# A change to a kernel

A Trainium2 kernel in raw Bass. Each change is traced through the code before it is run; then its result is given, and at the end why.

## The inputs

From the reference program:

~~~python
kernel_name = 'mk_prb_d2_jaxref_r4_2d12f4'
~~~

The reference program's inputs, by name, type and shape:

~~~text
L0_attn_x: float32 [1, 2048, 512]
L0_attn_Wqkv: float32 [512, 1536]
L0_attn_bqkv: float32 [1536]
L0_attn_Wo: float32 [512, 512]
L0_attn_bo: float32 [512]
L0_ffn_Wg: float32 [2, 512]
L0_ffn_W0a: float32 [1024, 512]
L0_ffn_b0a: float32 [1024]
L0_ffn_W0b: float32 [512, 1024]
L0_ffn_b0b: float32 [512]
L0_ffn_W1a: float32 [1024, 512]
L0_ffn_b1a: float32 [1024]
L0_ffn_W1b: float32 [512, 1024]
L0_ffn_b1b: float32 [512]
L1_attn_log_decay: float32 [16]
L1_attn_Wq: float32 [512, 512]
L1_attn_Wk: float32 [512, 512]
L1_attn_Wv: float32 [512, 512]
L1_attn_Wo: float32 [512, 512]
L1_attn_Wg1: float32 [512, 32]
L1_attn_Wg2: float32 [32, 512]
L1_attn_norm_w: float32 [512]
L1_ffn_w1: float32 [1408, 512]
L1_ffn_w2: float32 [1408, 512]
L1_ffn_w3: float32 [512, 1408]
~~~

## The kernel

This version passes the check below. Parts that the changes do not touch are left out, as marked.

~~~python
from contextlib import ExitStack
import numpy as np
import concourse.bass as bass
from concourse import mybir
F32 = mybir.dt.float32
F32R = mybir.dt.float32r
BF16 = mybir.dt.bfloat16
U32, I32 = mybir.dt.uint32, mybir.dt.int32
ALU = mybir.AluOpType
ACT = mybir.ActivationFunctionType
AX = mybir.AxisListType
P = 128
# ... lines 13 to 16 left out
NCH = T // CH
# ... lines 18 to 20 left out
TT = CH // P
# ... lines 22 to 42 left out
    def sem(self, name):
        self.sems.append(self.nc.alloc_semaphore(f"{self.name}_{name}"))
        return self.sems[-1]
# ... lines 46 to 49 left out
        self.eng, self.sem, self.base, self.n = eng, sem, base, 0
# ... lines 51 to 67 left out
def rows_of(ap, c):
    return ap[c * CH:(c + 1) * CH, :].rearrange("(t p) d -> p t d", p=P)
class WeightSplit:
    def __init__(self, st, width, pieces, depth=4, stage=None):
# ... lines 72 to 100 left out
    def wait(self, pe, n=None):
        pe.wait_ge(self.lo_done, len(self.pieces) if n is None else n)
class Quantizer:
    WIDTH = GH // 2
    PIECES = D * GH // P // WIDTH
    def __init__(self, st, weights):
# ... lines 107 to 113 left out
        self.cut, self.made, self.stored = st.sem("q_cut"), st.sem("q_made"), st.sem("q_stored")
    def run(self, pool):
# ... lines 116 to 124 left out
        def add(acc, x):
            step(pool.tensor_tensor(acc, acc, x, ALU.add))
        def fold(buf, n):
            while n > 1:
                add(buf[:, 0:n // 2], buf[:, n - n // 2:n])
# ... lines 130 to 135 left out
        for j, (w_d, q_d, sums_d) in enumerate(self.weights):
            load(w_d, 0)
            load(w_d, 1)
            for k in range(self.PIECES):
# ... lines 140 to 142 left out
                else:
                    magnitude(self.raw[k % 2][:], self.raw[k % 2][:])
                    add(self.below[:], self.raw[k % 2][:])
# ... lines 146 to 156 left out
            for i, half in enumerate((0.5, -0.5)):
                pool.tensor_scalar(self.thr[:, i:i + 1], self.total[:, 0:1], 1.0 / (D * GH), 1e-8, ALU.mult, ALU.add
# ... lines 159 to 163 left out
            for k in range(self.PIECES):
# ... lines 165 to 173 left out
                if n:
                    pool.wait_ge(self.stored, n * 16)
                pool.tensor_tensor(self.out[:], self.above[:], self.below[:], ALU.subtract).then_inc(self.made, 1)
                pool.wait_ge(self.made, n + 1)
                pool.dma_start(pieces_of(q_d)[k], self.out[:].bitcast(F32)).then_inc(self.stored, 16)
                if k + 2 < self.PIECES:
                    load(w_d, k + 2)
        pool.wait_ge(self.stored, len(self.weights) * self.PIECES * 16)
# ... lines 182 to 188 left out
def newton_step(dve, chain, out, tmp, var, eps):
    chain.link(dve.tensor_tensor(tmp, out, out, ALU.mult))
    chain.link(dve.scalar_tensor_tensor(out=tmp, in0=var, scalar=eps, in1=tmp, op0=ALU.add, op1=ALU.mult))
    chain.link(dve.tensor_scalar(tmp, tmp, -0.5, 1.5, ALU.mult, ALU.add))
    chain.link(dve.tensor_tensor(out, out, tmp, ALU.mult))
class TokenNorm:
    LINKS = 5
    def __init__(self, st, x, xh, xl, ident, turned_out, eps, raw=None):
# ... lines 197 to 205 left out
    def stats(self, dve, c, arrived):
        for t in range(TT):
            arrived(t)
# ... lines 209 to 253 left out
def load_queries(eng, q, p, t, qh_d, ql_d, aq_d, arrived):
    rows = slice(p * 2 * HD, (p + 1) * 2 * HD)
    for b, q_d in enumerate((qh_d, ql_d, qh_d)):
        eng.dma_start(q[b * HD:(b + 1) * HD, :, t].bitcast(F32),
                      q_d[rows, t].rearrange("(h f) t -> f h t", h=2)).then_inc(arrived, 16)
    eng.dma_start(q[QROWS:SROWS, :, t].bitcast(F32),
                  aq_d[p * 8:p * 8 + 8, t].rearrange("(h r) t -> r h t", h=2)).then_inc(arrived, 16)
def load_keys(eng, k, p, t, kh_d, kl_d, ak_d, arrived):
    rows = slice(p * 2 * HD, (p + 1) * 2 * HD)
    for b, k_d in enumerate((kh_d, kh_d, kl_d)):
        eng.dma_start(k[b * HD:(b + 1) * HD, :, t].bitcast(F32),
                      k_d[rows, t].rearrange("(h f) t -> f h t", h=2)).then_inc(arrived, 16)
    eng.dma_start(k[QROWS:KROWS, :, t].bitcast(F32),
                  ak_d[p * 12:p * 12 + 12, t].rearrange("(h r) t -> r h t", h=2)).then_inc(arrived, 16)
LOADS = 4
def normed_qkv_stage(nc, early, w_d, bqk_d, bv_d, x_d, cst_d, wg_d, diff, xn_d, qh_d, ql_d, kh_d, kl_d, v_d, alibi):
    NQK, NP = 2 * KT, 2 * KT + TT
    STATS_AT, ROOT_AT, NORM_AT, GATES_AT, TURN_AT, HIGH_AT, LOW_AT = 0, 1, 2, 4, 5, 6, 7
    with Stage(nc, "qkv") as st:
        wh, wl = st.sb("wh", [P, KT, 3 * D], F32R), st.sb("wl", [P, KT, 3 * D], F32R)
        thirds = [(slice(j * D, (j + 1) * D), k) for j in range(3) for k in range(KT)]
# ... lines 275 to 281 left out
        wg_in, wg_ready, gated = st.sem("wg_in"), st.sem("wg_ready"), st.sem("gated")
# ... lines 283 to 291 left out
        x_in = [st.sem(f"x_in{i}") for i in range(2)]
# ... lines 293 to 301 left out
        def _(sp):
            def load_x(c):
                if c >= 2:
                    sp.wait_ge(norm.turned, (c - 1) * KT)
                    sp.wait_ge(gated, (c - 1) * TT)
                    sp.wait_ge(xn_stored[c % 2], 16)
                sp.dma_start(x[c % 2][:], rows_of(x_d, c)).then_inc(x_in[c % 2], 16)
            for t in range(TT):
                sp.dma_start(x[0][:, t, :], rows_of(x_d, 0)[:, t, :]).then_inc(first_in[t], 16)
# ... lines 311 to 315 left out
            for c in range(NCH):
                sp.wait_ge(norm.normed, (c + 1) * TT)
                sp.dma_start(rows_of(xn_d, c), x[c % 2][:]).then_inc(xn_stored[c % 2], 16)
                if c + 2 < NCH:
                    load_x(c + 2)
                for m in range(NQK):
                    sp.wait_ge(lo_ready, c * NQK + m + 1)
                    f = slice(m % KT * P, (m % KT + 1) * P)
# ... lines 324 to 329 left out
                t = slice(c * CH, (c + 1) * CH)
# ... lines 331 to 333 left out
                sp.dma_start(rows_of(v_d, c), vb[:]).then_inc(v_stored, 16)
# ... lines 335 to 339 left out
        def _(pe):
            pe.wait_ge(ident_in, 16)
            norm.turn(pe, 0)
            for c in range(NCH):
                pe.wait_ge(norm.xl_ready, (c + 1) * KT)
                for m in range(NP):
# ... lines 346 to 350 left out
                    for k in range(KT):
                        edge = (k == 0, k == KT - 1)
                        if m < NQK:
                            s = slice(m * P, (m + 1) * P)
                            last = three_passes(pe, acc[:, m % 4, :], wh[:, k, s], wl[:, k, s],
                                                xh[c % 2][:, k, :], xl[c % 2][:, k, :], *edge)
                        else:
                            s = slice((m - NQK) * P, (m - NQK + 1) * P)
# ... lines 359 to 393 left out
        def _(dve):
            def first_tile(t):
                dve.wait_ge(first_in[t], 16)
            def chunk_in(c):
                return lambda t: dve.wait_ge(x_in[c % 2], ((c + 1) // 2) * 16) if t == 0 else None
# ... lines 399 to 402 left out
            def gates(c):
                for t in range(TT):
                    n = c * TT + t
                    dve.wait_ge(norm.normed, n + 1)
                    if n:
                        dve.wait_ge(gated, n)
                    dve.tensor_tensor_reduce(out=product[:], in0=x[c % 2][:, t, :], in1=wg[:, 0, :], scale=1.0, scalar=0.0,
                                             op0=ALU.mult, op1=ALU.add, accum_out=diff[:, n:n + 1]).then_inc(gated, 1)
# ... lines 411 to 423 left out
            for c in range(NCH):
                for m in range(NP):
                    dve.wait_ge(made, c * NP + m + 1)
                    if m < NQK:
# ... lines 428 to 430 left out
                        dve.tensor_scalar(full[:, m % 4, :], acc[:, m % 4, :], bqk[:, m:m + 1],
                                          float(HD) ** -0.5 if m < KT else 1.0,
                                          ALU.add, ALU.mult).then_inc(taken, 1)
                        if m:
                            low(n - 1)
                    else:
# ... lines 437 to 441 left out
                        dve.tensor_tensor(vb[:, t, :], acc[:, m % 4, :], bv[:], ALU.add).then_inc(taken, 1)
# ... lines 443 to 491 left out
class ScoreRing:
    def __init__(self):
        self.order = [("unit", v) for v in range(FIRST_LEAD)]
        for g in range(NPAIR * NS):
            self.order.append(("score", g))
            self.order += [("unit", v) for v in range(units_ahead(g), units_ahead(g + 1))]
        self.banks, self.freed, user = {}, {}, {}
        for i, product in enumerate(self.order):
# ... lines 500 to 503 left out
        self.age = {product: i for i, product in enumerate(self.order)}
# ... lines 505 to 508 left out
    def parts(self, ring, product):
        low, high = self.banks[product]
        if high == low + 1:
            return [(slice(0, 2), ring[:, low:high + 1, :])]
        return [(slice(h, h + 1), ring[:, b:b + 1, :]) for h, b in enumerate((low, high))]
# ... lines 514 to 518 left out
class Router:
# ... lines 520 to 540 left out
    def count(self, dve):
# ... lines 542 to 546 left out
        for i in range(self.PARTS - 1):
            shift = 2 ** i
            chain.link(dve.tensor_tensor(self.counts[:, i + 1, pad:], self.counts[:, i, pad:],
                                         self.counts[:, i, pad - shift:pad + QT - shift], ALU.add))
# ... lines 551 to 562 left out
    def places(self, dve):
# ... lines 564 to 568 left out
        chain.link(dve.tensor_scalar(rt.f1[:], rt.f0[:], -1.0, 1.0, ALU.mult, ALU.add))
        chain.link(dve.tensor_copy(rt.expert[:], rt.f1[:]))
        chain.link(dve.tensor_reduce(self.base, rt.f0[:], AX.X, ALU.add))
        chain.link(dve.tensor_scalar(self.base, self.base, float(P), None, ALU.mult))
        chain.link(dve.tensor_tensor(self.place, self.token, rank, ALU.subtract))
        chain.link(dve.tensor_scalar(self.place, self.place, self.base, None, ALU.add))
        chain.link(dve.tensor_tensor(rank, rank, self.place, ALU.subtract))
        chain.link(dve.tensor_scalar(rank, rank, -1.0, None, ALU.add))
        chain.link(dve.tensor_tensor(rank, rank, first, ALU.mult))
        chain.link(dve.tensor_tensor(self.place, self.place, rank, ALU.add))
# ... lines 579 to 591 left out
def attention_stage(nc, early, aq_d, ak_d, qh_d, ql_d, kh_d, kl_d, v_d, rows_d, att_d, sum_d, rt, route_d, w, ahead, ternary):
    with Stage(nc, "att") as st:
# ... lines 594 to 613 left out
        copied, stored = st.sem("copied"), [st.sem(f"stored{i}") for i in range(2)]
# ... lines 615 to 621 left out
        def v_cols(h):
            return slice(h * 2 * HD, (h + 1) * 2 * HD)
# ... lines 624 to 644 left out
        def _(sp):
# ... lines 646 to 649 left out
            first, late, whole = slice(0, T - CH), slice(T - CH, T), slice(0, T)
            def store(p, c):
                n = p * NCH + c
                sp.wait_ge(copied, n + 1)
                for h in range(2):
                    o, s = (HD, 0) if h == 0 else (2 * HD, 3 * HD)
                    sp.dma_start(att_d[(p * 2 + h) * HD:(p * 2 + h + 1) * HD, c * CH:(c + 1) * CH],
                                 att[o:o + HD, c % 2, :]).then_inc(stored[c % 2], 16)
                    sp.dma_start(sum_d[p * 2 + h:p * 2 + h + 1, c * CH:(c + 1) * CH], att[s:s + 1, c % 2, :]
                                 ).then_inc(stored[c % 2], 16)
# ... lines 660 to 753 left out
        def _(act):
            def copy_out(p, c):
                n = p * NCH + c
                act.wait_ge(summed, p * NS + CHUNK_END[c])
                if n >= 2:
                    act.wait_ge(stored[c % 2], n // 2 * 64)
# ... lines 760 to 784 left out
            for i in range(2):
                act.wait_ge(stored[i], NN // 2 * 64)
        @block.vector
        def _(dve):
            def over_heads(table, hs):
                return table.rearrange("p (a c) -> p a c", a=1).to_broadcast([P, hs.stop - hs.start, P])
            def take(v):
# ... lines 792 to 794 left out
                if masked_by_vector(v):
                    for hs, banks in rg.parts(ring, ("unit", v)):
                        block = banks[:, :, width - P:width]
                        last = dve.tensor_tensor(block, block, over_heads(neg_q32, hs), ALU.add)
# ... lines 799 to 803 left out
            def mask(g):
                off, _ = main_span(*MAIN[g % NS])
                for i, h in enumerate(rg.heads(("score", g))):
                    block = ring[:, rg.banks["score", g][h], off:off + P]
                    dve.wait_ge(scored, 2 * g + i + 1)
                    dve.tensor_tensor(block, block, neg_k, ALU.add).then_inc(masked, 1)
# ... lines 810 to 828 left out
            router.count(dve)
            dve.wait_ge(turned_set, 1)
            last_units = {last_unit_of(n): n for n in range(NN)}
            for kind, n in rg.order:
                if kind == "score" and on_diagonal(n):
                    mask(n)
                if kind == "unit":
# ... lines 836 to 871 left out
class ExpertWeights:
    def __init__(self, st, early, up_d, down_d, wo_d):
# ... lines 874 to 876 left out
        def pieces(e):
            up = [(up_d[e][k * P:(k + 1) * P, :], slice(k * FH, (k + 1) * FH)) for k in range(KT)]
            down = [(down_d[e][f * P:(f + 1) * P, :], slice(f * D, (f + 1) * D)) for f in range(FT)]
# ... lines 880 to 885 left out
def projection_stage(nc, w, rt, xg, spread_d, xn_d, x_d, att_d, sum_d, out_d):
# ... lines 887 to 889 left out
    HALVES = [slice(0, KT // 2), slice(KT // 2, KT)]
    with Stage(nc, "proj") as st:
# ... lines 892 to 898 left out
        at_in, x_in = ([st.sem(f"{n}{i}") for i in range(2)] for n in ("at_in", "x_in"))
# ... lines 900 to 902 left out
        made, added, stored = st.sem("made"), st.sem("added"), [st.sem(f"stored{i}") for i in range(2)]
# ... lines 904 to 911 left out
        def _(sp):
# ... lines 913 to 916 left out
            def load_rows(n):
                if n >= 2:
                    sp.wait_ge(stored[n % 2], n // 2 * 16)
                sp.dma_start(y_half(n), half_rows(x_d, n)).then_inc(x_in[n % 2], 16)
# ... lines 921 to 927 left out
            for n in range(NHC):
# ... lines 929 to 931 left out
                sp.dma_start(half_rows(out_d, n), y_half(n)).then_inc(stored[n % 2], 16)
                if n + 2 < NHC:
                    load_rows(n + 2)
            for i in range(2):
                sp.wait_ge(stored[i], NHC // 2 * 16)
        @block.tensor
        def _(pe):
            def widen(n):
                c, s = n // 2, slice(n % 2 * HC, (n % 2 + 1) * HC)
                heads = slice(c * QUAD, c * QUAD + NH)
# ... lines 942 to 951 left out
            for n in range(NHC):
                for t in range(PER):
# ... lines 954 to 956 left out
                    s = slice(t * P, (t + 1) * P)
# ... lines 958 to 985 left out
        def _(dve):
# ... lines 987 to 1003 left out
            for n in range(NHC):
# ... lines 1005 to 1007 left out
                dve.wait_ge(x_in[n % 2], (n // 2 + 1) * 16)
                for t in range(PER):
                    i = n * PER + t
                    dve.wait_ge(made, i + 1)
                    dve.tensor_tensor(y[:, i % 4, :], y[:, i % 4, :], acc[:, i % 4, :], ALU.add).then_inc(added, 1)
# ... lines 1013 to 1022 left out
def experts_stage(nc, w, rt, xg, ident, ba_d, bb_d, bo_d, xn_d, x1a_d, x1_d):
    HT = FT // 2
    with Stage(nc, "moe") as st:
# ... lines 1026 to 1034 left out
        gathered, fetched, stored = ([st.sem(f"{n}{i}") for i in range(k)]
                                     for n, k in (("gathered", 2), ("fetched", 3), ("stored", 3)))
# ... lines 1037 to 1138 left out
        def _(dve):
# ... lines 1140 to 1142 left out
            def select(j):
                if j:
                    dve.wait_ge(z_ready, 2 * j)
                dve.scalar_tensor_tensor(out=bsel[:].rearrange("p a n -> p (a n)"), in0=ba[:, 0, :], scalar=rt.f0[:, j:j + 1],
                                         in1=ba[:, 1, :], op0=ALU.mult, op1=ALU.add).then_inc(selected, 1)
            def z_half(j, half):
# ... lines 1149 to 1153 left out
                dve.tensor_tensor(z[:, half, :], up[:, half, :], bsel[:, half, :], ALU.add).then_inc(z_ready, 1)
            def mix(j, half):
                dve.wait_ge(gelued, 2 * j + half + 1)
                dve.wait_ge(relued, 2 * j + half + 1)
                dve.scalar_tensor_tensor(out=g[:, half, :], in0=g[:, half, :], scalar=rt.f0[:, j:j + 1],
                                         in1=r[:, half, :], op0=ALU.mult, op1=ALU.add).then_inc(mixed, 1)
# ... lines 1160 to 1162 left out
            def down_bias(j):
                if j:
                    dve.wait_ge(based, j)
                dve.scalar_tensor_tensor(out=bdn[:], in0=bb[:, 0, :], scalar=rt.f0[:, j:j + 1],
                                         in1=bb[:, 1, :], op0=ALU.mult, op1=ALU.add).then_inc(bdn_ready, 1)
            def finish(j):
                dve.wait_ge(downed, j + 1)
                dve.wait_ge(based, j + 1)
                dve.tensor_tensor(y[j % 3][:], y[j % 3][:], down[:, j % 2, :], ALU.add).then_inc(added, 1)
# ... lines 1172 to 1199 left out
        def _(pool):
# ... lines 1201 to 1203 left out
            def fetch_rows(j):
                if j >= 3:
                    pool.wait_ge(stored[j % 3], j // 3 * 16)
# ... lines 1207 to 1212 left out
            def base(j):
                pool.wait_ge(bdn_ready, j + 1)
                pool.wait_ge(fetched[j % 3], (j // 3 + 1) * 16)
                pool.tensor_tensor(y[j % 3][:], y[j % 3][:], bdn[:], ALU.add).then_inc(based, 1)
            def put(j):
                pool.wait_ge(added, j + 1)
                pool.indirect_dma_start(x1_d, bass.IndirectOffsetOnAxis(ap=rt.idx[:, j:j + 1], axis=0),
                                        y[j % 3][:], None).then_inc(stored[j % 3], 16)
# ... lines 1221 to 1224 left out
            pool.tensor_tensor(bb[:, 1, :], bb[:, 1, :], bo[:], ALU.add).then_inc(b_ready, 1)
# ... lines 1226 to 1241 left out
            for i in range(3):
                pool.wait_ge(stored[i], len(range(i, NT, 3)) * 16)
def glu_stage(nc, w1_d, w2_d, w3_d, xh_d, xl_d, resid_d, out_d):
    LOAD = 3
    with Stage(nc, "glu") as st:
# ... lines 1247 to 1258 left out
        x_in, r_in = [st.sem(f"x_in{i}") for i in range(2)], st.sem("r_in")
        upped, sig_ready, hid_ready = st.sem("upped"), st.sem("sig_ready"), st.sem("hid_ready")
        hi_ready, lo_ready, downed = st.sem("hi_ready"), st.sem("lo_ready"), st.sem("downed")
        added, y_ready, stored, y_free = st.sem("added"), st.sem("y_ready"), st.sem("stored"), st.sem("y_free")
# ... lines 1263 to 1265 left out
        def load_weights(eng, i):
            fs = slice(loads[i][0] * P, (loads[i][-1] + 1) * P)
# ... lines 1268 to 1272 left out
        def _(sp):
            load_weights(sp, 0)
            for r, par, c in chunk_loop(sp):
                sp.wait_ge(downed, c * GT + GT)
                sp.dma_start(xh[par][:].bitcast(F32), tok(feat(xh_d), c)).then_inc(x_in[par], 16)
                sp.dma_start(xl[par][:].bitcast(F32), tok(feat(xl_d), c)).then_inc(x_in[par], 16)
                sp.wait_ge(y_ready, c + 1)
                sp.dma_start(resid[:], some_rows(resid_d, c)).then_inc(r_in, 16)
        @block.tensor
        def _(pe):
            pe.sem_inc(downed, LEAD)
            for r, par, c in chunk_loop(pe):
                def up_product(f):
                    n = par * GT + f
                    s = slice(f * P, (f + 1) * P)
# ... lines 1288 to 1294 left out
                def down_product(f):
# ... lines 1296 to 1298 left out
                    for t in range(TT):
                        s = slice(t * P, (t + 1) * P)
# ... lines 1301 to 1303 left out
                pe.wait_ge(x_in[par], r * 32 + 32)
# ... lines 1305 to 1312 left out
        def _(act):
            act.wait_ge(x_in[0], 32)
# ... lines 1315 to 1329 left out
        def _(dve):
# ... lines 1331 to 1334 left out
            for r, par, c in chunk_loop(dve):
                def low(f):
                    n = par * GT + f
                    dve.wait_ge(hi_ready, c * GT + f + 1)
                    dve.tensor_tensor(hl[:, n % 2, :], hid[:, n % 2, :], hh[:, n % 2, :].bitcast(F32),
                                      ALU.subtract).then_inc(lo_ready, 1)
                for f in range(GT):
                    n = par * GT + f
                    dve.wait_ge(sig_ready, c * GT + f + 1)
                    dve.wait_ge(lo_ready, c * GT + f + 1)
                    dve.tensor_tensor(hid[:, n % 2, :], sig[:, n % 2, :], u2[:, n % 2, :], ALU.mult).then_inc(hid_ready, 1)
                    low(f)
                dve.wait_ge(y_free, c + 1)
                dve.wait_ge(r_in, c * 16 + 16)
                dve.wait_ge(downed, c * GT + GT + LEAD)
                dve.tensor_tensor(y[:], resid[:], down[:], ALU.add).then_inc(added, 1)
                dve.wait_ge(added, c + 2)
                dve.sem_inc(y_ready, 1)
        @block.gpsimd
        def _(pool):
            pool.sem_inc(y_free, 1)
            for r, par, c in chunk_loop(pool):
                wait_alone(pool, added, c + 2, passed)
                pool.dma_start(some_rows(out_d, c), y[:]).then_inc(stored, 16)
                pool.wait_ge(stored, c * 16 + 16)
                pool.sem_inc(y_free, 1)
NI = TT * KT
BANKS = 2
class Ring:
    READER = {"q": "act", "k": "act", "v": "act", "gk": "act", "norm": "dve", "turn": "dve", "out": "dve"}
    def __init__(self):
        order = []
# ... lines 1367 to 1372 stand in the diff
        self.at = {product: i for i, product in enumerate(order)}
    def made(self, kind, c, n=0):
        return self.at[kind, c, n] + 1
    def taken(self, kind, c, n=0):
        e = self.READER[kind]
        return e, sum(self.READER[p[0]] == e for p in self.order[:self.at[kind, c, n] + 1])
    def freed(self, kind, c, n=0):
        i = self.at[kind, c, n] - BANKS
        return self.order[i] if i >= 0 else None
def lightning_stage(nc, cst_d, w_d, wg1_d, wg2_d, decay_p_d, decay_f_d, norm_w_d, x_d, zh_d, zl_d, out_d):
    with Stage(nc, "lin") as st:
        NC = 4 * P + HD + KT * P + P + 1
        cst = st.sb("cst", [P, NC])
        at = np.cumsum([0, P, P, P, P, HD, KT * P, P, 1])
        dist, causal, cpos, diag, msel, spread, ident, kpos = (cst[:, a:b] for a, b in zip(at[:-1], at[1:]))
        names = ("q", "k", "v", "o")
        wh = {n: st.sb(f"w{n}h", [P, KT, D], F32R) for n in names}
        wl = {n: st.sb(f"w{n}l", [P, KT, D], F32R) for n in names}
        g1h, g1l = st.sb("g1h", [P, KT, P], F32R), st.sb("g1l", [P, KT, P], F32R)
        g2 = st.sb("g2", [P, P])
        ld_p, ld_f, nw = st.sb("ld_p", [P, KT]), st.sb("ld_f", [P, NH]), st.sb("nw", [P, KT])
        eps = st.sb("eps", [P, 1])
        pair_decay = st.sb("pair_decay", [P, NH, P])
        q_decay = st.sb("q_decay", [P, KT, P])
        k_decay16, k_decay = st.sb("k_decay16", [P, NH]), st.sb("k_decay", [P, D])
        c_decay = st.sb("c_decay", [P, KT])
        xh, xl = st.sb("xh", [P, KT, CH], F32R), st.sb("xl", [P, KT, CH], F32R)
        qt, qd = st.sb("qt", [P, KT, CH]), st.sb("qd", [P, KT, CH])
        kt_, kd = st.sb("kt", [P, KT, CH]), st.sb("kd", [P, KT, TT, P])
        v = st.sb("v", [P, TT, D])
        gk, sig = st.sb("gk", [P, CH]), st.sb("sig", [P, KT, CH])
        dec = st.sb("dec", [P, KT, HPG, P])
        state = [st.sb(f"state{i}", [P, KT, P]) for i in range(2)]
        fresh, decayed = st.sb("fresh", [P, KT, P]), st.sb("decayed", [P, KT, P])
        o_copy = st.sb("o_copy", [P, 2, KT, P])
        og, sq = sig, qd
        ogh, ogl = st.sb("ogh", [P, KT, CH], F32R), st.sb("ogl", [P, KT, CH], F32R)
        root, inv, tmp = gk, st.sb("inv", [P, CH]), st.sb("tmp", [P, CH])
        y, x = st.sb("y", [P, TT, D]), st.sb("x", [P, TT, D])
        order = ("q", "k", "v", "g1", "o")
        pieces = {n: [(w_d[n][k * P:(k + 1) * P, :], wh[n][:, k, :], wl[n][:, k, :]) for k in range(KT)] for n in names}
        pieces["g1"] = [(wg1_d[k * P:(k + 1) * P, :], g1h[:, k, :], g1l[:, k, :]) for k in range(KT)]
        ws = WeightSplit(st, D, [p for n in order for p in pieces[n]],
                         stage=[y[:, t, :] for t in range(TT)] + [
                             kd[:, g].rearrange("p t f -> p (t f)") for g in range(KT)])
        norm = TokenNorm(st, [x, x], [xh, xh], [xl, xl], ident, None, eps)
        ring, upd, o = st.ps("ring", [P, BANKS, CH]), st.ps("upd", [P, CH]), st.ps("o", [P, CH])
        wide = st.ps("wide", [P, HPG, CH])
        mean_sq = upd
        s_in, zeroed, expd, masked = st.sem("s_in"), st.sem("zeroed"), st.sem("expd"), st.sem("masked")
        g2_in = st.sem("g2_in")
# ... lines 1424 to 1430 stand in the diff
        o_made, updated, fresh_ready, state_ready = (st.sem(n) for n in ("o_made", "updated", "fresh_ready", "state_ready"))
        gated, squared, ms_made = st.sem("gated"), st.sem("squared"), st.sem("ms_made")
        root_ready, newton = st.sem("root_ready"), st.sem("newton")
        normed, hi_ready, lo_ready = st.sem("normed"), st.sem("hi_ready"), st.sem("lo_ready")
        stored = st.sem("stored")
        block = st.block()
        LINKS = 5
        rg = Ring()
        def bank(kind, c, n=0):
            return ring[:, rg.at[kind, c, n] % BANKS, :]
        def wait_taken(eng, kind, c, n=0):
            e, count = rg.taken(kind, c, n)
            eng.wait_ge(taken[e], count)
        def arrived(eng, kind, c, n=0):
            eng.wait_ge(made, rg.made(kind, c, n))
            return bank(kind, c, n)
        @block.sync
        def _(sp):
            for t in range(TT):
                sp.dma_start(x[:, t, :], rows_of(x_d, 0)[:, t, :]).then_inc(first_in[t], 16)
            for dst, src in ((cst, cst_d), (ld_p, decay_p_d), (ld_f, decay_f_d), (nw, norm_w_d)):
                sp.dma_start(dst[:], src).then_inc(s_in, 16)
            for j in range(2 * KT):
                ws.load(sp, j)
            sp.dma_start(g2[:], wg2_d).then_inc(g2_in, 16)
            for c in range(NCH):
                wait_taken(sp, "norm", c, TT - 1)
                for dst, src in ((zh_d, xh), (zl_d, xl)):
                    sp.dma_start(tok(feat(dst), c), src[:].bitcast(F32)).then_inc(z_stored, 16)
                if c + 1 < NCH:
                    sp.dma_start(x[:], rows_of(x_d, c + 1)).then_inc(x_in, 16)
# ... lines 1462 to 1467 stand in the diff
                    sp.wait_ge(stored, c * 16)
# ... lines 1469 to 1476 stand in the diff
        def _(pe):
            def slot(kind, c, n=0):
                freed = rg.freed(kind, c, n)
                if freed:
                    wait_taken(pe, *freed)
                return bank(kind, c, n)
            def projected(kind, c, n, w, x_first=False):
                out, s = slot(kind, c, n), slice(n * P, (n + 1) * P)
                for k in range(KT):
                    edge = (k == 0, k == KT - 1)
                    if x_first:
                        last = three_passes(pe, out, xh[:, k, s], xl[:, k, s], wh[w][:, k, :], wl[w][:, k, :], *edge)
                    else:
                        last = three_passes(pe, out, wh[w][:, k, s], wl[w][:, k, s], xh[:, k, :], xl[:, k, :], *edge)
                last.then_inc(made, 1)
            def norm_turn(c):
                for t in range(TT):
                    out = slot("norm", c, t)
                    pe.wait_ge(norm.normed, c * TT + t + 1)
                    for k in range(KT):
# ... lines 1497 to 1503 stand in the diff
                                     skip_group_check=True)
                last.then_inc(ms_made, 1)
            def spread_inverses(c):
                pe.wait_ge(newton, (c + 1) * LINKS)
                pe.wait_ge(score_taken, (c + 1) * NI)
                for g in range(KT):
# ... lines 1510 to 1520 stand in the diff
                                            k == 0, k == KT - 1)
                    last.then_inc(made, 1)
            def gates(c):
                wait_taken(pe, "gk", c)
                if c:
                    pe.wait_ge(score_taken, c * NI)
                    pe.wait_ge(normed, c * KT)
                for g in range(KT):
                    rows = slice(g * HD, (g + 1) * HD)
                    last = pe.matmul(wide[:, g, :], g2[rows, :], gk[rows, :], start=True, stop=True)
                last.then_inc(gate_made, 1)
            def scores(c, t):
                s = slice(t * P, (t + 1) * P)
                if t == 0:
                    wait_taken(pe, "q", c, KT - 1)
                    wait_taken(pe, "k", c, KT - 1)
                    pe.wait_ge(gate_taken, c + 1)
                else:
                    pe.wait_ge(score_taken, (c * TT + t) * KT)
                for g in range(KT):
                    for h in range(HPG):
                        rows = slice(h * HD, (h + 1) * HD)
                        last = pe.matmul(wide[:, h, g * P:(g + 1) * P], kt_[rows, g, s], qt[rows, g, s],
                                         start=True, stop=True)
                last.then_inc(scored, 1)
            def updates(c, t):
                n = c * TT + t
                if t == 0:
                    wait_taken(pe, "v", c, TT - 1)
                    wait_taken(pe, "turn", c, KT - 1)
                    if c:
# ... lines 1552 to 1558 left out
            def attend_before(c, t):
                n = c * TT + t
                s = slice(t * P, (t + 1) * P)
# ... lines 1562 to 1566 left out
                for g in range(KT):
                    out = slice(g * P, (g + 1) * P)
                    pe.matmul(o[:, out], state[n % 2][:, g, :], qd[:, g, s], start=g == 0, stop=False, skip_group_check=True)
            def attend_within(c, t, g):
                out = slice(g * P, (g + 1) * P)
                pe.wait_ge(score_taken, (c * TT + t) * KT + g + 1)
                for h in range(HPG):
                    f = (g * HPG + h) * HD
                    last = pe.matmul(o[h * HD:(h + 1) * HD, out], v[:, t, f:f + HD], dec[:, g, h, :],
                                     start=False, stop=True, skip_group_check=True)
                last.then_inc(o_made, 1)
            pe.wait_ge(s_in, 4 * 16)
            pe.wait_ge(g2_in, 16)
            pe.wait_ge(zeroed, 2)
            norm_turn(0)
            for c in range(NCH):
                wait_taken(pe, "norm", c, TT - 1)
                if c == 0:
                    ws.wait(pe, KT)
                for m in range(KT):
                    projected("q", c, m, "q")
                if c:
                    mean_squares(c - 1)
                if c == 0:
                    ws.wait(pe, 2 * KT)
                for m in range(KT):
                    projected("k", c, m, "k")
                if c:
                    spread_inverses(c - 1)
                if c == 0:
                    ws.wait(pe, 3 * KT)
                for t in range(TT):
                    projected("v", c, t, "v", True)
                if c == 0:
                    ws.wait(pe, 4 * KT)
                out = slot("gk", c)
                for k in range(KT):
                    last = three_passes(pe, out, g1h[:, k, :], g1l[:, k, :], xh[:, k, :], xl[:, k, :], k == 0, k == KT - 1)
# ... lines 1605 to 1611 stand in the diff
                    out = slot("turn", c, g)
                    wait_taken(pe, "k", c, g)
                    for t in range(TT):
                        last = pe.transpose(out[:, t * P:(t + 1) * P], kt_[:, g, t * P:(t + 1) * P], ident)
                    last.then_inc(made, 1)
                for t in range(TT):
                    scores(c, t)
                    updates(c, t)
# ... lines 1620 to 1626 stand in the diff
        def _(act):
            def take(dst, fn, kind, c, n=0):
                act.activation(dst, arrived(act, kind, c, n), fn).then_inc(taken["act"], 1)
# ... lines 1630 to 1635 stand in the diff
            def high(c):
                if c:
                    act.wait_ge(made, rg.made("out", c - 1, TT - 1))
                for g in range(KT):
                    act.wait_ge(normed, c * KT + g + 1)
                    act.activation(ogh[:, g, :], og[:, g, :], ACT.Copy).then_inc(hi_ready, 1)
            def split(names):
                for j, n in enumerate(order):
                    if n in names:
                        for k in range(KT):
                            ws.hi(act, j * KT + k)
            def norm_high(c):
                if c:
                    act.wait_ge(z_stored, c * 32)
                for t in range(TT):
                    rows = arrived(act, "norm", c, t).rearrange("p (k n) -> p k n", n=P)
                    act.activation(xh[:, :, t * P:(t + 1) * P], rows, ACT.Copy).then_inc(norm.xh_ready, 1)
            act.wait_ge(s_in, 4 * 16)
            for h in range(NH):
                if h == NH // 2:
                    act.wait_ge(zeroed, 2)
                    norm.take_root(act, 0)
                act.activation(pair_decay[:, h, :], dist, ACT.Exp, scale=ld_f[:, h:h + 1]).then_inc(expd, 1)
            for g in range(KT):
                act.activation(q_decay[:, g, :], cpos, ACT.Exp, scale=ld_p[:, g:g + 1]).then_inc(expd, 1)
            act.activation(k_decay16[:], ld_f[:], ACT.Exp, scale=kpos).then_inc(expd, 1)
            act.activation(c_decay[:], ld_p[:], ACT.Exp, scale=float(P)).then_inc(expd, 1)
            split(("q",))
            norm_high(0)
            split(("k",))
            for c in range(NCH):
                if c:
                    square(c - 1)
                    act.wait_ge(scored, c * TT)
                    act.wait_ge(qd_ready, c * KT)
                for g in range(KT):
                    take(qt[:, g, :], ACT.Silu, "q", c, g)
                if c + 1 < NCH:
                    norm.take_root(act, c + 1)
                if c:
                    take_root(c - 1)
                else:
                    split(("v", "g1"))
                for g in range(KT):
                    take(kt_[:, g, :], ACT.Silu, "k", c, g)
                if c:
                    high(c - 1)
                    act.wait_ge(o_made, c * NI)
                else:
                    split(("o",))
                for t in range(TT):
                    take(v[:, t, :], ACT.Silu, "v", c, t)
                if c:
                    act.wait_ge(newton, c * LINKS)
                take(gk[:], ACT.Copy, "gk", c)
                if c + 1 < NCH:
                    norm_high(c + 1)
                if c:
                    act.wait_ge(lo_ready, c * KT)
                act.wait_ge(gate_made, c + 1)
                act.activation(sig[:], wide[:], ACT.Sigmoid).then_inc(gate_taken, 1)
                for t in range(TT):
                    n = c * TT + t
                    act.wait_ge(o_made, (n + 1) * KT)
# ... lines 1700 to 1706 stand in the diff
        def _(dve):
            def invert(c):
                dve.wait_ge(root_ready, c + 1)
                if c:
                    dve.wait_ge(spread_made, c)
                chain = Chain(dve, newton, c * LINKS)
                rsqrt_newton(dve, chain, inv[:], tmp[:], root[:], mean_sq[:], LN_EPS)
                assert chain.n == LINKS
            def normalize(c):
                dve.wait_ge(spread_made, c + 1)
                for g in range(KT):
                    dve.scalar_tensor_tensor(out=og[:, g, :], in0=og[:, g, :], scalar=nw[:, g:g + 1],
                                             in1=wide[:, g, :], op0=ALU.mult, op1=ALU.mult).then_inc(normed, 1)
                for g in range(KT):
                    dve.wait_ge(hi_ready, c * KT + g + 1)
                    dve.tensor_tensor(ogl[:, g, :], og[:, g, :], ogh[:, g, :].bitcast(F32),
                                      ALU.subtract).then_inc(lo_ready, 1)
            def first_tile(t):
                dve.wait_ge(first_in[t], 16)
            def chunk_in(c):
                return lambda t: dve.wait_ge(x_in, c * 16) if t == 0 else None
            def norm_low(c):
                for t in range(TT):
                    s = slice(t * P, (t + 1) * P)
# ... lines 1731 to 1740 stand in the diff
                dve.wait_ge(scored, c * TT + t + 1)
                if n >= KT:
                    dve.wait_ge(o_made, n - KT + 1)
                dve.tensor_tensor(dec[:, g], wide[:, :, g * P:(g + 1) * P], pair_decay[:, g * HPG:(g + 1) * HPG, :],
                                  ALU.mult).then_inc(score_taken, 1)
            def advance(c, t):
                n = c * TT + t
                dve.wait_ge(updated, n + 1)
                if n:
                    dve.wait_ge(state_ready, n)
                dve.tensor_tensor(fresh[:], upd[:].rearrange("p (g f) -> p g f", f=P),
                                  diag.rearrange("p (a f) -> p a f", a=1).to_broadcast([P, KT, P]),
                                  ALU.mult).then_inc(fresh_ready, 1)
                dve.wait_ge(fresh_ready, n + 1)
                dve.wait_ge(decay_ready, n + 1)
                if n:
                    dve.wait_ge(o_made, n * KT)
                dve.tensor_tensor(state[(n + 1) % 2][:], decayed[:], fresh[:], ALU.add).then_inc(state_ready, 1)
            dve.memset(state[0][:], 0.0).then_inc(zeroed, 1)
            dve.memset(eps[:], LN_EPS).then_inc(zeroed, 1)
            norm.stats(dve, 0, first_tile)
            norm.normalize(dve, 0)
            norm_low(0)
            dve.wait_ge(expd, NH + KT + 2)
            for g in range(KT):
                s = slice(g * HPG, (g + 1) * HPG)
                dve.tensor_tensor(pair_decay[:, s, :], pair_decay[:, s, :],
                                  causal.rearrange("p (a c) -> p a c", a=1).to_broadcast([P, HPG, P]),
                                  ALU.mult).then_inc(masked, 1)
            dve.tensor_copy(k_decay[:].rearrange("p (h d) -> p h d", d=HD),
                            k_decay16[:].rearrange("p (h a) -> p h a", a=1).to_broadcast([P, NH, HD])).then_inc(masked, 1)
            dve.wait_ge(masked, KT + 1)
            for c in range(NCH):
                if c + 1 < NCH:
                    norm.stats(dve, c + 1, chunk_in(c + 1))
                if c:
                    invert(c - 1)
                    dve.wait_ge(ms_made, c)
                for g in range(KT):
                    wait_taken(dve, "q", c, g)
                    dve.tensor_tensor(qd[:, g, :].rearrange("p (t c) -> p t c", c=P),
                                      qt[:, g, :].rearrange("p (t c) -> p t c", c=P),
                                      q_decay[:, g:g + 1, :].to_broadcast([P, TT, P]), ALU.mult).then_inc(qd_ready, 1)
                if c:
                    normalize(c - 1)
# ... lines 1786 to 1794 stand in the diff
                        dve.wait_ge(updated, c * TT)
                    dve.tensor_tensor(kd[:, g, :, :], arrived(dve, "turn", c, g).rearrange("p (t f) -> p t f", f=P),
                                      k_decay[:, g * P:(g + 1) * P].rearrange("p (a f) -> p a f", a=1).to_broadcast([P, TT, P]),
                                      ALU.mult).then_inc(taken["dve"], 1)
                for t in range(TT):
# ... lines 1800 to 1806 stand in the diff
        def _(pool):
            pool.wait_ge(zeroed, 2)
            ws.lo_all(pool)
            pool.wait_ge(expd, NH + KT + 2)
            for c in range(NCH):
                for t in range(TT):
                    n, s = c * TT + t, slice(t * P, (t + 1) * P)
                    if n:
                        pool.wait_ge(state_ready, n)
                    pool.tensor_tensor(decayed[:], state[n % 2][:],
                                       c_decay[:].rearrange("p (g a) -> p g a", a=1).to_broadcast([P, KT, P]),
                                       ALU.mult).then_inc(decay_ready, 1)
                    if t == 0:
                        pool.wait_ge(gate_taken, c + 1)
                    pool.wait_ge(o_taken, n + 1)
                    pool.tensor_tensor(og[:, :, s], o_copy[:, n % 2], sig[:, :, s], ALU.mult).then_inc(gated, 1)
def lightning_constants():
    s, c = np.arange(P)[:, None], np.arange(P)[None, :]
    p = np.arange(P)[:, None]
    parts = [np.maximum(c - s, 0), c >= s, np.broadcast_to(c + 1, (P, P)), p // HD == c // HD,
             (p // HD == np.arange(HD)[None, :] % HPG) / HD]
    parts += [p == g * HD + c // HD for g in range(KT)]
    parts += [p == c, P - 1 - p]
    return np.concatenate([np.asarray(a, np.float32) for a in parts], axis=1)
def build(nc, i, out):
    def dram(name, shape, dt=F32):
        return nc.dram_tensor(name, shape, dt).ap()
    xn_d = dram("xn", [T, D])
    qh_d, ql_d, kh_d, kl_d = (dram(n, [D, T]) for n in ("q_hi", "q_lo", "k_hi", "k_lo"))
    v_d, att_d, sum_d = dram("v", [T, D]), dram("att", [D, T]), dram("softmax_sums", [NH, T])
    idx_d = dram("token_of_place", [NT * P, 1], U32)
    ternary = [(i[n], dram(f"{n}_ternary", list(i[n].shape)), dram(f"{n}_sums", [P])) for n in ("w1", "w2", "w3")]
# ... lines 1839 to 1862 left out
def kernel(**inputs):
# ... lines 1864 to 1891 left out
    for name, v in arrays.items():
        given[f"in_{name}"] = _np.ascontiguousarray(v)
        aps[name] = nc.dram_tensor(f"in_{name}", v.shape, _mybir.dt.from_np(v.dtype), kind="ExternalInput").ap()
    out = nc.dram_tensor("out", (T, D), F32, kind="ExternalOutput").ap()
# ... lines 1896 to 1898 left out
~~~

## The check

Each version is built for the chip and then run in the instruction-level simulator with its race detector on. The run must end, and the outputs must be finite and agree with the reference within bounds. A version can fail by a data race, a semaphore race, a deadlock, NaN or inf, wrong values, a read of memory that it has not written, or a refusal by the build. The simulator fills memory that was never written with NaN and refuses most reads of bytes that still belong to an earlier tile.

## Change 1, to the kernel above

~~~diff
--- before.py
+++ after.py
@@ -1367,6 +1367,10 @@
         for c in range(-1, NCH + 1):
             for kind, count, late in (("q", KT, 0), ("k", KT, 0), ("v", TT, 0), ("gk", 1, 0),
                                       ("norm", TT, -1), ("out", TT, 1), ("turn", KT, 0)):
+                if kind == "out" and c == NCH - 1:
+                    continue
+                if kind == "out" and c == NCH:
+                    order += [(kind, NCH - 2, n) for n in range(count)]
                 if 0 <= c - late < NCH:
                     order += [(kind, c - late, n) for n in range(count)]
         self.order = order
@@ -1424,7 +1428,7 @@
         scored, score_taken = st.sem("scored"), st.sem("score_taken")
         o_taken, decay_ready = st.sem("o_taken"), st.sem("decay_ready")
         gate_made, gate_taken, spread_made = st.sem("gate_made"), st.sem("gate_taken"), st.sem("spread_made")
-        x_in, r_in, z_stored = st.sem("x_in"), st.sem("r_in"), st.sem("z_stored")
+        x_in, r_in, z_stored, last_in = st.sem("x_in"), st.sem("r_in"), st.sem("z_stored"), st.sem("last_in")
         first_in = [st.sem(f"first_in{t}") for t in range(TT)]
         made, taken = st.sem("made"), {e: st.sem(f"taken_{e}") for e in ("act", "dve")}
         qd_ready = st.sem("qd_ready")
@@ -1462,6 +1466,9 @@
                 if c == 0:
                     for j in range(2 * KT, len(ws.pieces)):
                         ws.load(sp, j)
+                if c == NCH - 1:
+                    sp.dma_start(x[:], rows_of(x_d, c)).then_inc(last_in, 16)
+                    continue
                 if c:
                     wait_taken(sp, "out", c - 1, TT - 1)
                     sp.dma_start(rows_of(out_d, c - 1), y[:]).then_inc(stored, 16)
@@ -1469,8 +1476,9 @@
                 else:
                     ws.wait(sp)
                 sp.dma_start(y[:], rows_of(x_d, c)).then_inc(r_in, 16)
-            wait_taken(sp, "out", NCH - 1, TT - 1)
-            sp.dma_start(rows_of(out_d, NCH - 1), y[:]).then_inc(stored, 16)
+            for c in (NCH - 2, NCH - 1):
+                wait_taken(sp, "out", c, TT - 1)
+                sp.dma_start(rows_of(out_d, c), (x if c == NCH - 1 else y)[:]).then_inc(stored, 16)
             sp.wait_ge(stored, NCH * 16)
             sp.wait_ge(z_stored, NCH * 32)
         @block.tensor
@@ -1497,7 +1505,7 @@
                         last = pe.transpose(out[:, k * P:(k + 1) * P], x[:, t, k * P:(k + 1) * P], ident)
                     last.then_inc(made, 1)
             def mean_squares(c):
-                pe.wait_ge(squared, c + 1)
+                pe.wait_ge(squared, c + 1 if c + 1 < NCH else c + TT)
                 pe.wait_ge(fresh_ready, (c + 1) * TT)
                 for g in range(KT):
                     last = pe.matmul(mean_sq[g * HD:(g + 1) * HD, :], msel, sq[:, g, :], start=True, stop=True,
@@ -1510,11 +1518,11 @@
                     rows = slice(g * HD, (g + 1) * HD)
                     last = pe.matmul(wide[:, g, :], spread[rows, g * P:(g + 1) * P], inv[rows, :], start=True, stop=True)
                 last.then_inc(spread_made, 1)
-            def output(c):
+            def output(c, ts=range(TT)):
                 if c == 0:
                     ws.wait(pe)
                 pe.wait_ge(lo_ready, (c + 1) * KT)
-                for t in range(TT):
+                for t in ts:
                     out, s = slot("out", c, t), slice(t * P, (t + 1) * P)
                     for k in range(KT):
                         last = three_passes(pe, out, ogh[:, k, s], ogl[:, k, s], wh["o"][:, k, :], wl["o"][:, k, :],
@@ -1605,7 +1613,7 @@
                 last.then_inc(made, 1)
                 if c + 1 < NCH:
                     norm_turn(c + 1)
-                if c:
+                if c and c + 1 < NCH:
                     output(c - 1)
                 gates(c)
                 for g in range(KT):
@@ -1620,7 +1628,9 @@
                     attend_before(c, t)
                     for g in range(KT):
                         attend_within(c, t, g)
+            output(NCH - 2, range(0, TT // 2))
             mean_squares(NCH - 1)
+            output(NCH - 2, range(TT // 2, TT))
             spread_inverses(NCH - 1)
             output(NCH - 1)
         @block.scalar
@@ -1630,6 +1640,10 @@
             def square(c):
                 act.wait_ge(gated, (c + 1) * TT)
                 act.activation(sq[:], og[:], ACT.Square).then_inc(squared, 1)
+            def square_block(t):
+                s = slice(t * P, (t + 1) * P)
+                act.wait_ge(gated, (NCH - 1) * TT + t + 1)
+                act.activation(sq[:, :, s], og[:, :, s], ACT.Square).then_inc(squared, 1)
             def take_root(c):
                 act.wait_ge(ms_made, c + 1)
                 act.activation(root[:], mean_sq[:], ACT.Sqrt, bias=eps[:, 0:1]).then_inc(root_ready, 1)
@@ -1700,7 +1714,9 @@
                     if n >= 2:
                         act.wait_ge(gated, n - 1)
                     act.activation(o_copy[:, n % 2].rearrange("p g c -> p (g c)"), o[:], ACT.Copy).then_inc(o_taken, 1)
-            square(NCH - 1)
+                    if c + 1 == NCH and t:
+                        square_block(t - 1)
+            square_block(TT - 1)
             take_root(NCH - 1)
             high(NCH - 1)
         @block.vector
@@ -1731,10 +1747,14 @@
                     dve.wait_ge(norm.xh_ready, c * TT + t + 1)
                     dve.tensor_tensor(xl[:, :, s], arrived(dve, "norm", c, t).rearrange("p (k n) -> p k n", n=P),
                                       xh[:, :, s].bitcast(F32), ALU.subtract).then_inc(taken["dve"], 1)
-            def add_output(c):
-                dve.wait_ge(r_in, c * 16 + 16)
-                for t in range(TT):
-                    dve.tensor_tensor(y[:, t, :], y[:, t, :], arrived(dve, "out", c, t), ALU.add
+            def add_output(c, ts=range(TT)):
+                if c == NCH - 1:
+                    dve.wait_ge(last_in, 16)
+                else:
+                    dve.wait_ge(r_in, c * 16 + 16)
+                to = x if c == NCH - 1 else y
+                for t in ts:
+                    dve.tensor_tensor(to[:, t, :], to[:, t, :], arrived(dve, "out", c, t), ALU.add
                                       ).then_inc(taken["dve"], 1)
             def decay(c, t, g):
                 n = (c * TT + t) * KT + g
@@ -1786,9 +1806,9 @@
                 if c + 1 < NCH:
                     norm.normalize(dve, c + 1)
                     norm_low(c + 1)
-                if c:
+                if c and c + 1 < NCH:
                     add_output(c - 1)
-                else:
+                elif c == 0:
                     ws.wait(dve)
                 for g in range(KT):
                     if c and g == 0:
@@ -1800,7 +1820,9 @@
                     for g in range(KT):
                         decay(c, t, g)
                     advance(c, t)
+            add_output(NCH - 2, range(0, TT // 2))
             invert(NCH - 1)
+            add_output(NCH - 2, range(TT // 2, TT))
             normalize(NCH - 1)
             add_output(NCH - 1)
         @block.gpsimd
~~~

### Trace

1. Hunks in order.
- `Ring.__init__`: the ring products ("out", NCH-2, n) move from round NCH-1 to round NCH, ahead of ("out", NCH-1, n).
- Semaphores: `last_in` is added.
- `sp` loop: at c = NCH-1 the residual goes into `x` with `last_in`, and the old store and `y` reload are skipped.
- `sp` tail: two stores, chunk NCH-2 from `y` and NCH-1 from `x`.
- `mean_squares`: the last count becomes c + TT.
- PE `output`: takes `ts`, is skipped in loop trip NCH-1, and is split around `mean_squares(NCH-1)`.
- ACT: `square_block` writes `sq` (= `qd`) by token block in the last chunk.
- DVE: `add_output` takes `ts`, targets `x` for the last chunk, is skipped in trip NCH-1, and is split around `invert(NCH-1)`.

2. Ring order against PE order. Take TT = KT = 4 for illustration.
- Round c = -1 gives norm 0. A middle round gives q, k, v, gk, norm c+1, out c-1, turn c.
- Round NCH-1 gives q, k, v, gk, turn; norm is out of range and out is skipped.
- Round NCH gives out NCH-2 n=0..3, then out NCH-1 n=0..3.
- PE in trip NCH-1 issues q, k, v, gk, skips `output`, then issues turn. After the loop come out(NCH-2) 0,1, then 2,3, then out(NCH-1). `mean_squares` and `spread_inverses` use no ring slot.
- The `made` numbering therefore matches.

3. Does the DVE take order match too? The `taken["dve"]` order in the ring is norm, out, turn in middle rounds, and DVE runs `norm_low(c + 1)`, `add_output(c - 1)`, turn. In trip NCH-1 it takes the turns only, then out(NCH-2) 0,1, 2,3, and out(NCH-1). Both orders match. ACT's q, k, v, gk order is unchanged.

4. Bank reuse with two banks. In the last round turn 0 reuses the bank of v 3, and `slot` waits for ACT's take. Turn 1 reuses gk's bank and waits for that take. Out(NCH-2) 0,1 wait for turns 2,3. Out 2,3 wait for outs 0,1. Out(NCH-1) 0 waits for out(NCH-2) 2. Each reader's increment sits on its own reading instruction, so no engine pair meets in a bank.

5. Can the split tail deadlock?
- PE: out 0,1 need the turns taken, which happens inside the loop. `mean_squares(NCH-1)` needs `squared` and `fresh_ready`. Outs 2,3 need DVE to take 0,1.
- DVE takes 0,1 before `invert(NCH-1)`. `invert` needs `root_ready`, which comes from ACT after `ms_made`; PE gives that without waiting for `invert`.
- DVE then takes 2,3 before `normalize`.
- ACT `high(NCH-1)` waits for `rg.made("out", NCH-2, TT-1)`, which PE issues before `spread_inverses`. `spread_inverses` waits for `newton`, already supplied by `invert`.
- `normalize` waits for `spread_made`, then `hi_ready`; the final output waits for `lo_ready`. No cycle exists.

6. Count of `squared`. `square(c-1)` runs for c = 1..NCH-1, giving NCH-1. The last chunk adds TT: t = 1..TT-1 inside the loop plus one call after it. The wait c + TT with c = NCH-1 is NCH-1+TT, exactly the total. `mean_squares(NCH-2)` still waits for NCH-1, and only ACT increments it.

7. Does `square_block` overwrite `qd` while it is needed?
- The block t-1 write waits for `gated` at (NCH-1)*TT + t, which is pool's gating of block t-1.
- Pool had waited for `o_taken` n+1, and ACT's copy had waited for `o_made` at (n+1)*KT. Those increments follow `attend_before` of that block, the reader of `qd[:, g, s]`; the Trainium skill's TensorE page says matmuls complete in program order.
- `attend_before` for block t reads other columns, and `scores` reads `qt`, not `qd`.
- DVE's write of `qd` must precede the PE read; that wait stands in left-out lines that the change leaves alone.
- The source block `og[:, :, s]` is complete at the same `gated` count, and pool's next write is to other columns.

8. Does ACT waiting inside its loop stop pool? At trip t ACT issues `o_copy` t first, then waits for gating of block t-1. That gating needs `o_taken` at (NCH-1)*TT + t, already given, plus `gate_taken`, which ACT's own `sig` activation gives before this loop, and `state_ready` for that block, which comes from earlier DVE advances. DVE's `decay` and `advance` need PE scores and updates. PE's next step can need at most the `o` copy that ACT has already made. It flows.

9. Overwriting `x` by the last residual. `wait_taken(sp, "norm", NCH-1, TT-1)` is met after DVE's last `norm_low`. That instruction waited for `made`, carried by the PE transposes that read `x`; the transposes waited for `norm.normed`, hence for DVE's statistics and normalization. No later `norm.stats` exists, because it is gated by `c + 1 < NCH`. The z stores read `xh` and `xl`, not `x`. All old readers and writers of `x` are ordered before the DMA.

10. Arrival counts. `last_in` gets one 16 and is awaited at 16. `x_in` gets NCH-1 loads, with a highest wait of (NCH-1)*16. `r_in` gets loads for c = 0..NCH-2, and `add_output(NCH-2)` waits for (NCH-2)*16+16, all of them. No partial DMA count can satisfy either, as each is the full total at that point.

11. Lifetime of `y`. It holds the NCH-2 residual, loaded after `stored` reached (NCH-2)*16. The skipped reload in trip NCH-1 means nothing replaces it. The tail waits for out(NCH-2, TT-1) before storing `y`, and for out(NCH-1, TT-1) before storing `x`. Stores inside the loop cover 0..NCH-3, which is NCH-2 of them; two more make NCH, matching `NCH * 16`.

12. `ogh` and `ogl` of chunk NCH-2 now live longer. Next writer of `ogh`: `high(NCH-1)`, behind the `made` wait on out(NCH-2, TT-1). Next writer of `ogl`: `normalize(NCH-1)`, behind `hi_ready` from that same `high`. Both close. `high(NCH-2)` still waits on out NCH-3, issued in trip NCH-2, since `c and c + 1 < NCH` holds there.

13. Waits removed with the skipped calls. PE loses `lo_ready` in trip NCH-1, but `gates` waits for `normed`, and ACT waits for `lo_ready` before writing `sig`. DVE loses only `r_in` and the out arrivals; the turn path waits on its own `made`. The `mean_sq` bank is written after `fresh_ready` NCH*TT as before, and `wide` after `score_taken`.

14. Legality and names. `square_block` is a three-dimensional SBUF activation with equal shapes. `to[:, t, :]` in `x` is [P, D] fp32, like `y`, with the other input in PSUM. No buffer grows; one semaphore is added, and the allocator's total is not visible.

15. Weighing. Nothing failed. The riskiest access is the blockwise write into `qd`, closed by `act.wait_ge(gated, (NCH - 1) * TT + t + 1)`; next is the residual DMA into `x`, closed by the norm `wait_taken`. The version is expected to run to the end with unchanged values.

Verdict before the run: it passes the check (chance of passing: 90 in 100).

### Result

The version passed the check. It also gave the right result on a Trainium2 chip.

## Why change 1 passed

A near version failed with a semaphore race:

~~~text
SemaphoreRace: DVE (I-17714) waits for semaphore $131 lin_r_in >= 48, which can be met by SP (I-14764) (incremented it to 48) and also by SP (I-14768) (incremented it to 64): on hardware the wait may pass after either.
~~~

From that version to this one:

~~~diff
--- before.py
+++ after.py
@@ -1429,5 +1429,5 @@
         o_taken, decay_ready = st.sem("o_taken"), st.sem("decay_ready")
         gate_made, gate_taken, spread_made = st.sem("gate_made"), st.sem("gate_taken"), st.sem("spread_made")
-        x_in, r_in, z_stored = st.sem("x_in"), st.sem("r_in"), st.sem("z_stored")
+        x_in, r_in, z_stored, last_in = st.sem("x_in"), st.sem("r_in"), st.sem("z_stored"), st.sem("last_in")
         first_in = [st.sem(f"first_in{t}") for t in range(TT)]
         made, taken = st.sem("made"), {e: st.sem(f"taken_{e}") for e in ("act", "dve")}
@@ -1468,5 +1468,5 @@
                         ws.load(sp, j)
                 if c == NCH - 1:
-                    sp.dma_start(x[:], rows_of(x_d, c)).then_inc(r_in, 16)
+                    sp.dma_start(x[:], rows_of(x_d, c)).then_inc(last_in, 16)
                     continue
                 if c:
@@ -1749,5 +1749,8 @@
                                       xh[:, :, s].bitcast(F32), ALU.subtract).then_inc(taken["dve"], 1)
             def add_output(c, ts=range(TT)):
-                dve.wait_ge(r_in, c * 16 + 16)
+                if c == NCH - 1:
+                    dve.wait_ge(last_in, 16)
+                else:
+                    dve.wait_ge(r_in, c * 16 + 16)
                 to = x if c == NCH - 1 else y
                 for t in ts:
~~~

The delicate place is the residual count. The change moves `add_output(NCH - 2, ...)` behind the chunk loop, while SP issues the last residual load as soon as `wait_taken(sp, "norm", c, TT - 1)` passes, with nothing waiting for that addition. The message fixes NCH: `lin_r_in >= 48` is `c * 16 + 16` at c = NCH-2 = 2, so NCH is 4. In the near version the load into `x` also incremented `r_in`. The increments to 48 (most likely the `y` load) and 64 (the `x` load) could both be outstanding at DVE's wait for 48, which is the race the message names. The rule is in the message, and the Trainium skill's DMA page gives the mechanism: with two DMAs in flight on one semaphore, early engine completions of the later one can fill the earlier one's count.

Here `.then_inc(last_in, 16)` and `dve.wait_ge(last_in, 16)` separate the loads. `r_in` then ends at 48, its full total. Its earlier loads are ordered: `wait_taken(sp, "out", c - 1, TT - 1)` makes SP wait for DVE additions that follow DVE's previous `r_in` wait. In the kernel before the change that same wait stood ahead of the last residual load as well.

The trace in hindsight. The forecast was right. Step 10 decided it: `last_in` has one load and one wait for 16, and `r_in` ends at (NCH-1)*16 = 48, the value the last `r_in` wait asks for. It did not spell out why earlier `r_in` loads cannot overlap a pending wait; SP's wait on the previous output does that. Step 15 ranked the `qd` write and the `x` load as riskiest, rather than the count.

Step 7's order of DVE's `qd` write before the PE read, and step 8's claim about what PE can need from the `o` copy, rest partly on left-out lines; the pass settles both for the simulator, and the chip result was also right. The semaphore total left open in step 14 is settled by the build.

To carry over. When a change delays a consumer's wait past the issue of a later DMA that used to be held behind it, check whether both DMAs increment the same semaphore, and whether anything orders the later one after the wait or after the earlier one's completion.
